# A change to a kernel

A Trainium2 kernel in Tile for eight cores. Each change is traced through the code before it is run; then its result is given, and at the end why.

## The inputs

From the reference program:

~~~python
kernel_name = 'mk_flamingo_gated_d1_seqx_r4_1289a8'
~~~

The reference program's inputs, by name, type and shape, before any split over the cores:

~~~text
x: bfloat16 [32, 128, 256]
ctx_1024: bfloat16 [32, 128, 256]
g_xattn: bfloat16 [1]
g_ffn: bfloat16 [1]
L0_xattn_w: bfloat16 [1, 1, 256]
L0_xattn_u: bfloat16 [1, 1, 256]
L0_ffn_clip_x: bfloat16 [1]
L0_ffn_clip_down: bfloat16 [1]
L0_ffn_w_gate: bfloat16 [704, 256]
L0_ffn_w_up: bfloat16 [704, 256]
L0_ffn_w_down: bfloat16 [256, 704]
~~~

## The kernel

This version passes the check below.

~~~python
from concourse import mybir
import concourse.bass as bass
from concourse.replica_groups import CoreAddress, get_dma_mask_from_physical, logical_to_physical_core_id
MESH = ("core_a", "core_b", "hbm")
F32 = mybir.dt.float32
BF = mybir.dt.bfloat16
F16 = mybir.dt.float16
ALU = mybir.AluOpType
AF = mybir.ActivationFunctionType
AX = mybir.AxisListType
POOL = mybir.EngineType.Pool
G = [list(range(8))]
MAGIC = 1536.0
EPS = 1e-5
def input_shard_spec():
    return {
        "x": (MESH, None, None),
        "ctx_1024": (None, None, MESH),
        "L0_xattn_w": (None, None, MESH),
        "L0_xattn_u": (None, None, MESH),
        "L0_ffn_w_gate": (MESH, None),
        "L0_ffn_w_up": (MESH, None),
        "L0_ffn_w_down": (MESH, None),
    }
def peers(arm):
    base = arm.logical - arm.logical % 8
    me = arm.logical % 8
    for d in range(1, 8):
        q = (me + d) % 8
        phys = logical_to_physical_core_id(base + q, arm.node_id_4)
        yield q, CoreAddress.from_physical(phys), get_dma_mask_from_physical(arm.pa.phys, phys)
def kernel(tc, ins, outs):
    nc = tc.nc
    V, S, P, T = nc.vector, nc.scalar, nc.gpsimd, nc.tensor
    x, ctx = ins["x"], ins["ctx_1024"]
    out = outs[0]
    from contextlib import ExitStack
    E = mybir.EngineType
    with ExitStack() as es:
        es.enter_context(tc.manual_schedule(engines={E.DVE, E.Activation, E.PE, E.SP}))
        sb = es.enter_context(tc.sbuf_pool(name="sb", bufs=1))
        big = es.enter_context(tc.psum_pool(name="big", bufs=4))
        ptr = es.enter_context(tc.psum_pool(name="ptr", bufs=2))
        psm = es.enter_context(tc.psum_pool(name="psm", bufs=2))
        def t(shape, dt, name):
            return sb.tile(shape, dt, name=name)
        S.preload_act_table_set("natural_log_exp_and_others")
        wv = t([128, 32], BF, "wv")
        uv = t([128, 32], BF, "uv")
        ctxt = t([128, 32, 32], BF, "ctxt")
        xt = t([128, 4, 256], BF, "xt")
        par = t([128, 4], BF, "par")
        wgu = t([88, 2, 256], BF, "wgu")
        wd = t([32, 704], BF, "wd")
        nc.sync.dma_start(out=wv[:], in_=ins["L0_xattn_w"][:, :, :].rearrange("a b c -> (a b) c").to_broadcast([128, 32]))
        for q in range(2):
            nc.sync.dma_start(out=ctxt[:, 16 * q:16 * q + 16], in_=ctx[16 * q:16 * q + 16].rearrange("b t c -> t b c"))
        nc.sync.dma_start(out=uv[:], in_=ins["L0_xattn_u"][:, :, :].rearrange("a b c -> (a b) c").to_broadcast([128, 32]))
        for i, n in enumerate(("g_xattn", "g_ffn", "L0_ffn_clip_x", "L0_ffn_clip_down")):
            P.dma_start(out=par[:, i:i + 1], in_=ins[n][:].unsqueeze(0).to_broadcast([128, 1]))
        nc.sync.dma_start(out=xt[:], in_=x[:, :, :].rearrange("b t c -> t b c"))
        nc.sync.dma_start(out=wgu[:, 0], in_=ins["L0_ffn_w_gate"][:, :])
        nc.sync.dma_start(out=wgu[:, 1], in_=ins["L0_ffn_w_up"][:, :])
        nc.sync.dma_start(out=wd[:], in_=ins["L0_ffn_w_down"][:, :])
        dif = t([128, 128], F32, "dif")
        P.iota(dif[:], pattern=[[1, 128]], base=0, channel_multiplier=-1, allow_small_or_imprecise_dtypes=True)
        Dm = t([128, 128], F32, "Dm")
        idf = t([128, 128], F32, "idf")
        idb = t([128, 128], BF, "idb")
        idh = t([128, 128], F16, "idh")
        ones = t([1, 128], F32, "ones")
        epst = t([128, 1], F32, "epst")
        mag = t([128, 1], F32, "mag")
        h = t([128, 6, 512], BF, "h")
        dmine = t([128, 6, 32], BF, "dmine")
        V.memset(ones[:], 1.0)
        V.memset(epst[:], EPS)
        V.memset(mag[:], MAGIC)
        V.memset(dmine[64:128, 5], 0.0)
        V.memset(h[64:128, 5], 0.0)
        V.scalar_tensor_tensor(Dm[:], dif[:], -1.0, dif[:], ALU.mult, ALU.max)
        V.tensor_scalar(Dm[:], Dm[:], -1.0, 0.0, ALU.add, ALU.max)
        arg = t([128, 32, 128], F32, "arg")
        K = t([128, 32, 128], BF, "K")
        X = t([128, 2, 32, 32], BF, "X")
        X2 = t([128, 2, 32, 32], BF, "X2")
        eu = t([128, 32], F32, "eu")
        eum = t([128, 32], BF, "eum")
        def mkarg(eng, a, b):
            eng.tensor_tensor(out=arg[:, a:b], in0=Dm[:].unsqueeze(1).to_broadcast([128, b - a, 128]),
                              in1=wv[:, a:b].unsqueeze(2).to_broadcast([128, b - a, 128]), op=ALU.mult)
        def mkK(a, b):
            S.activation(K[:, a:b], arg[:, a:b], AF.Exp)
        mkarg(P, 24, 32)
        for a in (0, 4):
            mkarg(V, a, a + 4)
            mkK(a, a + 4)
        V.tensor_scalar(idf[:], dif[:], 0.0, None, ALU.is_equal)
        V.tensor_copy(idb[:], idf[:])
        mkarg(V, 8, 16)
        for q in range(2):
            S.activation(X[:, 0, 16 * q:16 * q + 16], ctxt[:, 16 * q:16 * q + 16], AF.Exp)
        mkarg(V, 16, 24)
        S.activation(eu[:], uv[:], AF.Exp)
        V.tensor_scalar(eum[:], eu[:], -1.0, None, ALU.add)
        P.tensor_tensor(out=X2[:, 0], in0=X[:, 0], in1=eum[:].unsqueeze(1).to_broadcast([128, 32, 32]), op=ALU.mult)
        V.tensor_tensor(out=X[:, 1], in0=X[:, 0], in1=ctxt[:], op=ALU.mult)
        V.tensor_tensor(out=X2[:, 1], in0=X[:, 1], in1=eum[:].unsqueeze(1).to_broadcast([128, 32, 32]), op=ALU.mult)
        V.tensor_copy(idh[:], idf[:])
        mkK(8, 16)
        pe = t([128, 4], F32, "pe")
        S.activation(pe[:, 0:2], par[:, 0:2], AF.Exp, scale=2.0)
        S.activation(pe[:, 2:4], par[:, 2:4], AF.Exp, scale=-1.0)
        mkK(24, 32)
        mkK(16, 24)
        tg = t([128, 2], F32, "tg")
        sc = t([128, 2], F32, "sc")
        V.tensor_scalar(pe[:], pe[:], 1.0, None, ALU.add)
        V.reciprocal(pe[:], pe[:])
        V.tensor_scalar(tg[:], pe[:, 0:2], -2.0, 1.0, ALU.mult, ALU.add)
        V.tensor_scalar(sc[:], pe[:, 2:4], 1.0 / 127.0, None, ALU.mult)
        wkv = t([128, 32, 32], BF, "wkv")
        wmx = t([88, 2], F32, "wmx")
        wiv = t([88, 2], F32, "wiv")
        dmx = t([32, 1], F32, "dmx")
        div = t([32, 1], F32, "div")
        dsc = t([32, 1], F32, "dsc")
        st = t([128, 4, 6], F32, "st")
        mv = t([128, 4, 2], F32, "mv")
        rs = t([128, 4], F32, "rs")
        nrs = t([128, 4], F32, "nrs")
        mrs = t([128, 4], F32, "mrs")
        banks = {}
        def bank(g):
            ps = big.tile([128, 8, 2, 32], F32, name="bank")
            for c in range(8):
                T.matmul(ps[:, c], K[:, 8 * g + c], X[:, :, :, 8 * g + c], start=c == 0, stop=False, skip_group_check=True)
            T.matmul(ps[:].rearrange("p c j b -> p (c j) b"), idb[:], X2[:, :, :, 8 * g:8 * g + 8].rearrange("p j b c -> p c j b"), start=False, stop=True, skip_group_check=True)
            lnd = t([128, 8, 32], F32, f"lnd{g}")
            S.activation(lnd[:], ps[:, :, 0], AF.Ln)
            S.activation(lnd[:], lnd[:], AF.Exp, scale=-1.0)
            banks[g] = (ps, lnd)
        def mul(g):
            ps, lnd = banks[g]
            V.scalar_tensor_tensor(wkv[:, :, 8 * g:8 * g + 8].rearrange("p b c -> p c b"), ps[:, :, 1], tg[:, 0:1], lnd[:], ALU.mult, ALU.mult)
        for g in (0, 1, 3, 2):
            bank(g)
        V.tensor_reduce(wmx[:], wgu[:], AX.X, ALU.max, apply_absolute_value=True)
        V.tensor_scalar(wmx[:], wmx[:], 1.0 / 127.0, None, ALU.mult)
        V.reciprocal(wiv[:], wmx[:])
        mul(0)
        V.tensor_reduce(dmx[:], wd[:], AX.X, ALU.max, apply_absolute_value=True)
        V.tensor_scalar(dmx[:], dmx[:], 1.0 / 127.0, None, ALU.mult)
        V.reciprocal(div[:], dmx[:])
        V.tensor_tensor(out=dsc[:], in0=dmx[:], in1=tg[:32, 1:2], op=ALU.mult)
        mul(1)
        def stats(src, st, mv, b):
            V.bn_stats(st[:, b], src[:, b])
            V.bn_aggr(mv[:, b], st[:, b])
        stats(xt, st, mv, 0)
        stats(xt, st, mv, 1)
        mul(3)
        stats(xt, st, mv, 2)
        stats(xt, st, mv, 3)
        mul(2)
        S.activation(rs[:], mv[:, :, 1], AF.Ln, bias=epst[:])
        S.activation(rs[:], rs[:], AF.Exp, scale=-0.5)
        V.tensor_scalar(nrs[:], rs[:], -1.0, None, ALU.mult)
        V.tensor_tensor(out=mrs[:], in0=mv[:, :, 0], in1=rs[:], op=ALU.mult)
        rcv = t([128, 8, 4, 32], BF, "rcv")
        with tc.collective(replica_groups=G, shared_outs=[rcv[:]], sems=2) as cc:
            r1, l1 = cc.sems
            for arm in tc.SwitchCoreId([POOL], n=128):
                me = arm.logical % 8
                tot = 0
                for q, tgt, mask in peers(arm):
                    cc.remote_dma(rcv[:, me], wkv[:, 4 * q:4 * q + 4], remote_sem=r1, local_sem=l1, pid=tgt.pnc, routing_id=tgt.rid, dma_engine_mask=mask)
                    tot += bin(mask).count("1")
                P.tensor_copy(rcv[:, me], wkv[:, 4 * me:4 * me + 4])
                cc.wait_inc(r1, tot, acquire=[rcv[:]])
                cc.wait_inc(l1, tot, acquire_for_writing=[wkv[:]])
        sg = t([128, 4, 256], F32, "sg")
        sgt = t([128, 4, 256], BF, "sgt")
        for b in range(4):
            S.activation(sg[:, b], xt[:, b], AF.Exp, scale=nrs[:, b:b + 1], bias=mrs[:, b:b + 1])
            S.activation(sg[:, b], sg[:, b], AF.Ln, bias=1.0)
            S.activation(sgt[:, b], sg[:, b], AF.Exp, scale=-1.0)
        wq = t([88, 2, 256], F16, "wq")
        wqb = t([88, 2, 256], BF, "wqb")
        dq = t([32, 704], F16, "dq")
        dqb = t([32, 704], BF, "dqb")
        for j in range(2):
            V.tensor_scalar(wq[:, j], wgu[:, j], wiv[:, j:j + 1], MAGIC, ALU.mult, ALU.add)
        for j in range(2):
            V.tensor_scalar(wqb[:, j], wq[:, j], -MAGIC, wmx[:, j:j + 1], ALU.add, ALU.mult)
        V.tensor_scalar(dq[:], wd[:], div[:], MAGIC, ALU.mult, ALU.add)
        V.tensor_scalar(dqb[:], dq[:], -MAGIC, dsc[:], ALU.add, ALU.mult)
        gmine = t([128, 2, 2, 88], BF, "gmine")
        gall = t([128, 2, 2, 8, 88], BF, "gall")
        dall = t([128, 8, 6, 32], BF, "dall")
        pt = ptr.tile([128, 544], BF, name="tr")
        for ht in range(2):
            for j in range(2):
                o = (ht * 2 + j) * 88
                T.transpose(pt[:, o:o + 88], wqb[:, j, 128 * ht:128 * ht + 128], idb[:88, :88])
        for k in range(6):
            n = 128 if k < 5 else 64
            T.transpose(pt[:n, 352 + 32 * k:352 + 32 * k + 32], dqb[:, 128 * k:128 * k + n], idb[:32, :32])
        V.tensor_copy(gmine[:].rearrange("p a b c -> p (a b c)"), pt[:, 0:352])
        V.tensor_copy(dmine[:, 0:5].rearrange("p a b -> p (a b)"), pt[:, 352:512])
        V.tensor_copy(dmine[:64, 5], pt[:64, 512:544])
        with tc.collective(replica_groups=G, shared_outs=[gall[:], dall[:]], sems=2) as cc:
            r2, l2 = cc.sems
            for arm in tc.SwitchCoreId([POOL], n=128):
                me = arm.logical % 8
                tot = 0
                for q, tgt, mask in peers(arm):
                    kw = dict(remote_sem=r2, local_sem=l2, pid=tgt.pnc, routing_id=tgt.rid, dma_engine_mask=mask)
                    for ht in range(2):
                        for j in range(2):
                            cc.remote_dma(gall[:, ht, j, me], gmine[:, ht, j], **kw)
                    cc.remote_dma(dall[:, me], dmine[:], **kw)
                    tot += 5 * bin(mask).count("1")
                P.tensor_copy(gall[:, :, :, me].rearrange("p a b c -> p (a b) c"), gmine[:].rearrange("p a b c -> p (a b) c"))
                P.tensor_copy(dall[:, me], dmine[:])
                cc.wait_inc(r2, tot, acquire=[gall[:], dall[:]])
                cc.wait_inc(l2, tot, acquire_for_writing=[gmine[:], dmine[:]])
        fin = t([128, 8, 4, 256], BF, "fin")
        for r in range(1, 8):
            P.memset(fin[:, r].bitcast(F32), 0.0)
        x1 = t([128, 4, 256], BF, "x1")
        yy = t([128, 4, 256], BF, "yy")
        st2 = t([128, 4, 6], F32, "st2")
        mv2 = t([128, 4, 2], F32, "mv2")
        rs2 = t([128, 4], F32, "rs2")
        xn = t([128, 4, 256], F16, "xn")
        m1 = t([128, 4], F32, "m1")
        m1r = t([128, 1], F32, "m1r")
        pT = [ptr.tile([128, 512], F16, name="tr") for _ in range(2)]
        def xnorm(a):
            S.activation(rs2[:, a:a + 2], mv2[:, a:a + 2, 1], AF.Ln, bias=epst[:])
            S.activation(rs2[:, a:a + 2], rs2[:, a:a + 2], AF.Exp, scale=-0.5)
            for b in (a, a + 1):
                V.tensor_scalar(xn[:, b], x1[:, b], mv2[:, b, 0:1], rs2[:, b:b + 1], ALU.subtract, ALU.mult)
                for ht in range(2):
                    T.transpose(pT[ht][:, 128 * b:128 * b + 128], xn[:, b, 128 * ht:128 * ht + 128], idh[:])
        def front(b):
            V.tensor_tensor(out=yy[:, b].rearrange("p (r c) -> p r c", r=8), in0=sgt[:, b].rearrange("p (r c) -> p r c", r=8), in1=rcv[:, :, b], op=ALU.mult)
            V.tensor_tensor(out=x1[:, b], in0=xt[:, b], in1=yy[:, b], op=ALU.add)
            stats(x1, st2, mv2, b)
        front(0)
        front(1)
        front(2)
        xnorm(0)
        front(3)
        V.tensor_reduce(m1[:, 0:2], xn[:, 0:2], AX.X, ALU.max, apply_absolute_value=True)
        xnorm(2)
        S.preload_act_table_set("silu_and_others")
        V.tensor_reduce(m1[:, 2:4], xn[:, 2:4], AX.X, ALU.max, apply_absolute_value=True)
        V.tensor_reduce(m1r[:], m1[:], AX.X, ALU.max)
        ids = [t([128, 128], F32, f"ids{i}") for i in range(2)]
        def allmax(m, i):
            pq = psm.tile([1, 128], F32, name="sm")
            T.matmul(pq[:], m[:], ids[i][:], start=True, stop=True)
            s1 = t([1, 1], F32, f"s1{i}")
            s8 = t([1, 8], F32, f"s8{i}")
            V.tensor_reduce(s1[:], pq[:], AX.X, ALU.max)
            with tc.collective(replica_groups=G, shared_outs=[s8[:]], sems=1) as cc:
                (r,) = cc.sems
                inc = cc.remote_dma_broadcast_einops(s8[:], s1[:], remote_sem=r, repeat="R p f -> S p (R f)")
                cc.wait_inc(r, inc, acquire=[s8[:]])
            pb = psm.tile([128, 8], F32, name="sm")
            T.matmul(pb[:], ones[:], s8[:], start=True, stop=True)
            mm = t([128, 1], F32, f"mm{i}")
            iv = t([128, 1], F32, f"iv{i}")
            V.tensor_reduce(mm[:], pb[:], AX.X, ALU.max)
            V.reciprocal(iv[:], mm[:])
            return mm, iv
        for i in range(2):
            P.tensor_tensor(out=ids[i][:], in0=idf[:], in1=sc[:, i:i + 1].to_broadcast([128, 128]), op=ALU.mult)
        sx, ix = allmax(m1r, 0)
        xq = t([128, 2, 512], F16, "xq")
        xqT = t([128, 2, 512], BF, "xqT")
        V.tensor_scalar(xq[:, 0], pT[0][:], ix[:], MAGIC, ALU.mult, ALU.add)
        S.activation(xq[:, 1], pT[1][:], AF.Identity, scale=ix[:], bias=mag[:])
        for ht in range(2):
            V.tensor_scalar(xq[:, ht], xq[:, ht], MAGIC + 127.0, MAGIC - 128.0, ALU.min, ALU.max)
            V.tensor_scalar(xqT[:, ht], xq[:, ht], -MAGIC, None, ALU.add)
        m2k = t([128, 6], F32, "m2k")
        gv = gall[:].rearrange("p a b r c -> p a b (r c)")
        NP = 4
        for k in range(6):
            M = 128 if k < 5 else 64
            pgu = []
            for j in range(2):
                pg = big.tile([128, 512], F32, name="bank")
                for ht in range(2):
                    T.matmul(pg[:M], gv[:, ht, j, 128 * k:128 * k + M], xqT[:, ht], start=ht == 0, stop=ht == 1)
                pgu.append(pg)
            sgk = t([128, 512], F32, f"sgk{k}")
            S.activation(sgk[:M], pgu[0][:M], AF.Silu, scale=sx[:M])
            V.scalar_tensor_tensor(h[:M, k], pgu[1][:M], sx[:M], sgk[:M], ALU.mult, ALU.mult)
            if k > 0:
                V.tensor_reduce(m2k[:, k - 1:k], h[:, k - 1], AX.X, ALU.max, apply_absolute_value=True)
        V.tensor_reduce(m2k[:, 5:6], h[:, 5], AX.X, ALU.max, apply_absolute_value=True)
        m2 = t([128, 1], F32, "m2")
        V.tensor_reduce(m2[:], m2k[:], AX.X, ALU.max)
        sh, ih = allmax(m2, 1)
        hq = t([128, 6, 512], F16, "hq")
        hb = t([128, 6, 512], BF, "hb")
        hs = [slice(128 * b, 128 * b + 128) for b in range(4)]
        V.tensor_scalar(hq[:, :, hs[0]], h[:, :, hs[0]], ih[:], MAGIC, ALU.mult, ALU.add)
        for b in range(1, 4):
            S.activation(hq[:, :, hs[b]], h[:, :, hs[b]], AF.Identity, scale=ih[:], bias=mag[:])
        def quant(b):
            V.tensor_scalar(hq[:, :, hs[b]], hq[:, :, hs[b]], MAGIC + 127.0, MAGIC - 128.0, ALU.min, ALU.max)
            V.tensor_scalar(hb[:, :, hs[b]], hq[:, :, hs[b]], -MAGIC, None, ALU.add)
        quant(0)
        for b in range(4):
            po = big.tile([128, 256], F32, name="bank")
            for k in range(6):
                n = 128 if k < 5 else 64
                T.matmul(po[:].rearrange("p (r c) -> p r c", r=8), hb[:n, k, hs[b]], dall[:n, :, k], start=k == 0, stop=k == 5)
            if b < 3:
                quant(b + 1)
            V.scalar_tensor_tensor(fin[:, 0, b], po[:], sh[:], x1[:, b], ALU.mult, ALU.add)
        with tc.collective(replica_groups=G, shared_outs=[fin[:, 1:]], sems=5) as cc:
            rr, l5 = cc.sems[:4], cc.sems[4]
            for arm in tc.SwitchCoreId([POOL], n=128):
                me = arm.logical % 8
                if me == 0:
                    cc.wait_entry_barrier(synchronizes=[fin[:, 1:]])
                    tot = 0
                    for q, tgt, mask in peers(arm):
                        tot += bin(mask).count("1")
                    for b in range(4):
                        cc.wait_inc(rr[b], tot, acquire=[fin[:, 1:, b]])
                else:
                    for b in range(4):
                        for q, tgt, mask in peers(arm):
                            if q == 0:
                                cc.remote_dma(fin[:, me, b], fin[:, 0, b], remote_sem=rr[b], local_sem=l5, pid=tgt.pnc, routing_id=tgt.rid, dma_engine_mask=mask)
                                n = bin(mask).count("1")
                    cc.wait_inc(l5, 4 * n, acquire_for_writing=[fin[:, 0]])
        for b in range(4):
            nc.sync.dma_start(out=out[:, :, :].rearrange("(r f) t c -> f t r c", f=4)[b], in_=fin[:, :, b])
~~~

## The check

Each version is built for the chip and then run in the instruction-level simulator with its race detector on. The run must end, and the outputs must be finite and agree with the reference within bounds. A version can fail by a data race, a semaphore race, a deadlock, NaN or inf, wrong values, a read of memory that it has not written, or a refusal by the build. The simulator fills memory that was never written with NaN and refuses most reads of bytes that still belong to an earlier tile. Tile gives a tile its slot at its first write; tiles of one tag take their slots in the order in which the code first writes them, while other ready work may be reordered; a deadlock over slots is found when the kernel is built.

## Change 1, to the kernel above

~~~diff
--- before.py
+++ after.py
@@ -25,8 +25,8 @@
 def peers(arm):
     base = arm.logical - arm.logical % 8
     me = arm.logical % 8
-    for d in range(1, 8):
-        q = (me + d) % 8
+    for d in (4, 5, 6, 7, 1, 2, 3):
+        q = d < 4 and me // 4 * 4 + (me + d) % 4 or (me // 4 * 4 + 4) % 8 + (me + d) % 4
         phys = logical_to_physical_core_id(base + q, arm.node_id_4)
         yield q, CoreAddress.from_physical(phys), get_dma_mask_from_physical(arm.pa.phys, phys)
 def kernel(tc, ins, outs):
@@ -45,6 +45,8 @@
         def t(shape, dt, name):
             return sb.tile(shape, dt, name=name)
         S.preload_act_table_set("natural_log_exp_and_others")
+        dif = t([128, 128], F32, "dif")
+        P.iota(dif[:], pattern=[[1, 128]], base=0, channel_multiplier=-1, allow_small_or_imprecise_dtypes=True)
         wv = t([128, 32], BF, "wv")
         uv = t([128, 32], BF, "uv")
         ctxt = t([128, 32, 32], BF, "ctxt")
@@ -57,13 +59,11 @@
             nc.sync.dma_start(out=ctxt[:, 16 * q:16 * q + 16], in_=ctx[16 * q:16 * q + 16].rearrange("b t c -> t b c"))
         nc.sync.dma_start(out=uv[:], in_=ins["L0_xattn_u"][:, :, :].rearrange("a b c -> (a b) c").to_broadcast([128, 32]))
         for i, n in enumerate(("g_xattn", "g_ffn", "L0_ffn_clip_x", "L0_ffn_clip_down")):
-            P.dma_start(out=par[:, i:i + 1], in_=ins[n][:].unsqueeze(0).to_broadcast([128, 1]))
+            S.dma_start(out=par[:, i:i + 1], in_=ins[n][:].unsqueeze(0).to_broadcast([128, 1]))
         nc.sync.dma_start(out=xt[:], in_=x[:, :, :].rearrange("b t c -> t b c"))
         nc.sync.dma_start(out=wgu[:, 0], in_=ins["L0_ffn_w_gate"][:, :])
         nc.sync.dma_start(out=wgu[:, 1], in_=ins["L0_ffn_w_up"][:, :])
         nc.sync.dma_start(out=wd[:], in_=ins["L0_ffn_w_down"][:, :])
-        dif = t([128, 128], F32, "dif")
-        P.iota(dif[:], pattern=[[1, 128]], base=0, channel_multiplier=-1, allow_small_or_imprecise_dtypes=True)
         Dm = t([128, 128], F32, "Dm")
         idf = t([128, 128], F32, "idf")
         idb = t([128, 128], BF, "idb")
@@ -95,31 +95,34 @@
         for a in (0, 4):
             mkarg(V, a, a + 4)
             mkK(a, a + 4)
-        V.tensor_scalar(idf[:], dif[:], 0.0, None, ALU.is_equal)
-        V.tensor_copy(idb[:], idf[:])
-        mkarg(V, 8, 16)
         for q in range(2):
             S.activation(X[:, 0, 16 * q:16 * q + 16], ctxt[:, 16 * q:16 * q + 16], AF.Exp)
+        S.activation(eu[:], uv[:], AF.Exp)
+        mkK(24, 32)
+        mkarg(V, 8, 16)
+        V.tensor_scalar(idf[:], dif[:], 0.0, None, ALU.is_equal)
         mkarg(V, 16, 24)
-        S.activation(eu[:], uv[:], AF.Exp)
+        V.tensor_copy(idb[:], idf[:])
+        for q in range(2):
+            V.tensor_tensor(out=X[:, 1, 16 * q:16 * q + 16], in0=X[:, 0, 16 * q:16 * q + 16], in1=ctxt[:, 16 * q:16 * q + 16], op=ALU.mult)
         V.tensor_scalar(eum[:], eu[:], -1.0, None, ALU.add)
-        P.tensor_tensor(out=X2[:, 0], in0=X[:, 0], in1=eum[:].unsqueeze(1).to_broadcast([128, 32, 32]), op=ALU.mult)
-        V.tensor_tensor(out=X[:, 1], in0=X[:, 0], in1=ctxt[:], op=ALU.mult)
-        V.tensor_tensor(out=X2[:, 1], in0=X[:, 1], in1=eum[:].unsqueeze(1).to_broadcast([128, 32, 32]), op=ALU.mult)
+        for j in range(2):
+            V.tensor_tensor(out=X2[:, j], in0=X[:, j], in1=eum[:].unsqueeze(1).to_broadcast([128, 32, 32]), op=ALU.mult)
         V.tensor_copy(idh[:], idf[:])
         mkK(8, 16)
         pe = t([128, 4], F32, "pe")
         S.activation(pe[:, 0:2], par[:, 0:2], AF.Exp, scale=2.0)
         S.activation(pe[:, 2:4], par[:, 2:4], AF.Exp, scale=-1.0)
-        mkK(24, 32)
         mkK(16, 24)
         tg = t([128, 2], F32, "tg")
         sc = t([128, 2], F32, "sc")
         V.tensor_scalar(pe[:], pe[:], 1.0, None, ALU.add)
         V.reciprocal(pe[:], pe[:])
-        V.tensor_scalar(tg[:], pe[:, 0:2], -2.0, 1.0, ALU.mult, ALU.add)
+        V.tensor_scalar(tg[:, 0:1], pe[:, 0:1], -1.0, 0.5, ALU.mult, ALU.add)
+        V.tensor_scalar(tg[:, 1:2], pe[:, 1:2], -2.0, 1.0, ALU.mult, ALU.add)
         V.tensor_scalar(sc[:], pe[:, 2:4], 1.0 / 127.0, None, ALU.mult)
-        wkv = t([128, 32, 32], BF, "wkv")
+        wkv = t([128, 4, 32, 8], BF, "wkv")
+        rcv = t([128, 4, 8, 4, 8], BF, "rcv")
         wmx = t([88, 2], F32, "wmx")
         wiv = t([88, 2], F32, "wiv")
         dmx = t([32, 1], F32, "dmx")
@@ -128,71 +131,73 @@
         st = t([128, 4, 6], F32, "st")
         mv = t([128, 4, 2], F32, "mv")
         rs = t([128, 4], F32, "rs")
-        nrs = t([128, 4], F32, "nrs")
         mrs = t([128, 4], F32, "mrs")
         banks = {}
+        ORD = (0, 3, 1, 2)
         def bank(g):
             ps = big.tile([128, 8, 2, 32], F32, name="bank")
             for c in range(8):
                 T.matmul(ps[:, c], K[:, 8 * g + c], X[:, :, :, 8 * g + c], start=c == 0, stop=False, skip_group_check=True)
             T.matmul(ps[:].rearrange("p c j b -> p (c j) b"), idb[:], X2[:, :, :, 8 * g:8 * g + 8].rearrange("p j b c -> p c j b"), start=False, stop=True, skip_group_check=True)
-            lnd = t([128, 8, 32], F32, f"lnd{g}")
-            S.activation(lnd[:], ps[:, :, 0], AF.Ln)
-            S.activation(lnd[:], lnd[:], AF.Exp, scale=-1.0)
-            banks[g] = (ps, lnd)
+            banks[g] = (ps, t([128, 8, 32], F32, f"lnd{g}"))
+        def ln(g):
+            S.activation(banks[g][1][:], banks[g][0][:, :, 0], AF.Ln)
+        def ex(g):
+            S.activation(banks[g][1][:], banks[g][1][:], AF.Exp, scale=-1.0)
         def mul(g):
             ps, lnd = banks[g]
-            V.scalar_tensor_tensor(wkv[:, :, 8 * g:8 * g + 8].rearrange("p b c -> p c b"), ps[:, :, 1], tg[:, 0:1], lnd[:], ALU.mult, ALU.mult)
-        for g in (0, 1, 3, 2):
+            V.scalar_tensor_tensor(wkv[:, g].rearrange("p b c -> p c b"), ps[:, :, 1], tg[:, 0:1], lnd[:], ALU.mult, ALU.mult)
+        for g in ORD:
             bank(g)
-        V.tensor_reduce(wmx[:], wgu[:], AX.X, ALU.max, apply_absolute_value=True)
-        V.tensor_scalar(wmx[:], wmx[:], 1.0 / 127.0, None, ALU.mult)
-        V.reciprocal(wiv[:], wmx[:])
-        mul(0)
-        V.tensor_reduce(dmx[:], wd[:], AX.X, ALU.max, apply_absolute_value=True)
-        V.tensor_scalar(dmx[:], dmx[:], 1.0 / 127.0, None, ALU.mult)
-        V.reciprocal(div[:], dmx[:])
-        V.tensor_tensor(out=dsc[:], in0=dmx[:], in1=tg[:32, 1:2], op=ALU.mult)
-        mul(1)
+        ln(0), ln(3), ex(0), ex(3), ln(1), ln(2), ex(1), ex(2)
         def stats(src, st, mv, b):
             V.bn_stats(st[:, b], src[:, b])
             V.bn_aggr(mv[:, b], st[:, b])
-        stats(xt, st, mv, 0)
-        stats(xt, st, mv, 1)
-        mul(3)
-        stats(xt, st, mv, 2)
-        stats(xt, st, mv, 3)
+        V.tensor_reduce(wmx[:], wgu[:], AX.X, ALU.max, apply_absolute_value=True)
+        mul(0)
+        V.tensor_scalar(wmx[:], wmx[:], 1.0 / 127.0, None, ALU.mult)
+        for b in range(4):
+            V.bn_stats(st[:, b], xt[:, b])
+            if b == 1:
+                mul(3)
+            if b == 2:
+                V.reciprocal(wiv[:], wmx[:])
+        for b in range(4):
+            V.bn_aggr(mv[:, b], st[:, b])
+        P.tensor_scalar(rs[:], mv[:, :, 1], EPS, -0.5, ALU.add, ALU.pow)
+        mul(1)
         mul(2)
-        S.activation(rs[:], mv[:, :, 1], AF.Ln, bias=epst[:])
-        S.activation(rs[:], rs[:], AF.Exp, scale=-0.5)
-        V.tensor_scalar(nrs[:], rs[:], -1.0, None, ALU.mult)
-        V.tensor_tensor(out=mrs[:], in0=mv[:, :, 0], in1=rs[:], op=ALU.mult)
-        rcv = t([128, 8, 4, 32], BF, "rcv")
+        P.tensor_scalar(rs[:], rs[:], 0.5, None, ALU.mult)
+        V.scalar_tensor_tensor(mrs[:], mv[:, :, 0], -1.0, rs[:], ALU.mult, ALU.mult)
         with tc.collective(replica_groups=G, shared_outs=[rcv[:]], sems=2) as cc:
             r1, l1 = cc.sems
             for arm in tc.SwitchCoreId([POOL], n=128):
                 me = arm.logical % 8
                 tot = 0
-                for q, tgt, mask in peers(arm):
-                    cc.remote_dma(rcv[:, me], wkv[:, 4 * q:4 * q + 4], remote_sem=r1, local_sem=l1, pid=tgt.pnc, routing_id=tgt.rid, dma_engine_mask=mask)
-                    tot += bin(mask).count("1")
-                P.tensor_copy(rcv[:, me], wkv[:, 4 * me:4 * me + 4])
+                for g in ORD:
+                    for q, tgt, mask in peers(arm):
+                        cc.remote_dma(rcv[:, g, me], wkv[:, g, 4 * q:4 * q + 4], remote_sem=r1, local_sem=l1, pid=tgt.pnc, routing_id=tgt.rid, dma_engine_mask=mask)
+                        tot += bin(mask).count("1")
+                for g in ORD:
+                    P.tensor_copy(rcv[:, g, me], wkv[:, g, 4 * me:4 * me + 4])
                 cc.wait_inc(r1, tot, acquire=[rcv[:]])
                 cc.wait_inc(l1, tot, acquire_for_writing=[wkv[:]])
-        sg = t([128, 4, 256], F32, "sg")
-        sgt = t([128, 4, 256], BF, "sgt")
+        S.preload_act_table_set("silu_and_others")
+        th = t([128, 4, 256], BF, "th")
         for b in range(4):
-            S.activation(sg[:, b], xt[:, b], AF.Exp, scale=nrs[:, b:b + 1], bias=mrs[:, b:b + 1])
-            S.activation(sg[:, b], sg[:, b], AF.Ln, bias=1.0)
-            S.activation(sgt[:, b], sg[:, b], AF.Exp, scale=-1.0)
+            S.activation(th[:, b], xt[:, b], AF.Tanh, scale=rs[:, b:b + 1], bias=mrs[:, b:b + 1])
+        V.tensor_reduce(dmx[:], wd[:], AX.X, ALU.max, apply_absolute_value=True)
         wq = t([88, 2, 256], F16, "wq")
         wqb = t([88, 2, 256], BF, "wqb")
         dq = t([32, 704], F16, "dq")
         dqb = t([32, 704], BF, "dqb")
         for j in range(2):
             V.tensor_scalar(wq[:, j], wgu[:, j], wiv[:, j:j + 1], MAGIC, ALU.mult, ALU.add)
+        V.tensor_scalar(dmx[:], dmx[:], 1.0 / 127.0, None, ALU.mult)
         for j in range(2):
             V.tensor_scalar(wqb[:, j], wq[:, j], -MAGIC, wmx[:, j:j + 1], ALU.add, ALU.mult)
+        V.reciprocal(div[:], dmx[:])
+        V.tensor_tensor(out=dsc[:], in0=dmx[:], in1=tg[:32, 1:2], op=ALU.mult)
         V.tensor_scalar(dq[:], wd[:], div[:], MAGIC, ALU.mult, ALU.add)
         V.tensor_scalar(dqb[:], dq[:], -MAGIC, dsc[:], ALU.add, ALU.mult)
         gmine = t([128, 2, 2, 88], BF, "gmine")
@@ -209,25 +214,27 @@
         V.tensor_copy(gmine[:].rearrange("p a b c -> p (a b c)"), pt[:, 0:352])
         V.tensor_copy(dmine[:, 0:5].rearrange("p a b -> p (a b)"), pt[:, 352:512])
         V.tensor_copy(dmine[:64, 5], pt[:64, 512:544])
-        with tc.collective(replica_groups=G, shared_outs=[gall[:], dall[:]], sems=2) as cc:
-            r2, l2 = cc.sems
+        with tc.collective(replica_groups=G, shared_outs=[gall[:], dall[:]], sems=3) as cc:
+            r2, r3, l2 = cc.sems
             for arm in tc.SwitchCoreId([POOL], n=128):
                 me = arm.logical % 8
                 tot = 0
-                for q, tgt, mask in peers(arm):
-                    kw = dict(remote_sem=r2, local_sem=l2, pid=tgt.pnc, routing_id=tgt.rid, dma_engine_mask=mask)
-                    for ht in range(2):
-                        for j in range(2):
-                            cc.remote_dma(gall[:, ht, j, me], gmine[:, ht, j], **kw)
-                    cc.remote_dma(dall[:, me], dmine[:], **kw)
-                    tot += 5 * bin(mask).count("1")
+                for i in range(2):
+                    for q, tgt, mask in peers(arm):
+                        kw = dict(local_sem=l2, pid=tgt.pnc, routing_id=tgt.rid, dma_engine_mask=mask)
+                        if i == 0:
+                            for ht in range(2):
+                                for j in range(2):
+                                    cc.remote_dma(gall[:, ht, j, me], gmine[:, ht, j], remote_sem=r2, **kw)
+                        else:
+                            cc.remote_dma(dall[:, me], dmine[:], remote_sem=r3, **kw)
+                            tot += bin(mask).count("1")
                 P.tensor_copy(gall[:, :, :, me].rearrange("p a b c -> p (a b) c"), gmine[:].rearrange("p a b c -> p (a b) c"))
                 P.tensor_copy(dall[:, me], dmine[:])
-                cc.wait_inc(r2, tot, acquire=[gall[:], dall[:]])
-                cc.wait_inc(l2, tot, acquire_for_writing=[gmine[:], dmine[:]])
+                cc.wait_inc(r2, 4 * tot, acquire=[gall[:]])
+                cc.wait_inc(r3, tot, acquire=[dall[:]])
+                cc.wait_inc(l2, 5 * tot, acquire_for_writing=[gmine[:], dmine[:]])
         fin = t([128, 8, 4, 256], BF, "fin")
-        for r in range(1, 8):
-            P.memset(fin[:, r].bitcast(F32), 0.0)
         x1 = t([128, 4, 256], BF, "x1")
         yy = t([128, 4, 256], BF, "yy")
         st2 = t([128, 4, 6], F32, "st2")
@@ -237,31 +244,48 @@
         m1 = t([128, 4], F32, "m1")
         m1r = t([128, 1], F32, "m1r")
         pT = [ptr.tile([128, 512], F16, name="tr") for _ in range(2)]
-        def xnorm(a):
-            S.activation(rs2[:, a:a + 2], mv2[:, a:a + 2, 1], AF.Ln, bias=epst[:])
-            S.activation(rs2[:, a:a + 2], rs2[:, a:a + 2], AF.Exp, scale=-0.5)
-            for b in (a, a + 1):
-                V.tensor_scalar(xn[:, b], x1[:, b], mv2[:, b, 0:1], rs2[:, b:b + 1], ALU.subtract, ALU.mult)
-                for ht in range(2):
-                    T.transpose(pT[ht][:, 128 * b:128 * b + 128], xn[:, b, 128 * ht:128 * ht + 128], idh[:])
-        def front(b):
-            V.tensor_tensor(out=yy[:, b].rearrange("p (r c) -> p r c", r=8), in0=sgt[:, b].rearrange("p (r c) -> p r c", r=8), in1=rcv[:, :, b], op=ALU.mult)
+        nmr = t([128, 2], F32, "nmr")
+        def split(ap):
+            return ap.rearrange("p (r g c) -> p r g c", r=8, g=4)
+        def f1(b):
+            V.scalar_tensor_tensor(split(yy[:, b]), split(th[:, b]), 1.0, rcv[:, :, :, b].rearrange("p g r c -> p r g c"), ALU.add, ALU.mult)
+        def f2(b):
             V.tensor_tensor(out=x1[:, b], in0=xt[:, b], in1=yy[:, b], op=ALU.add)
-            stats(x1, st2, mv2, b)
-        front(0)
-        front(1)
-        front(2)
-        xnorm(0)
-        front(3)
-        V.tensor_reduce(m1[:, 0:2], xn[:, 0:2], AX.X, ALU.max, apply_absolute_value=True)
-        xnorm(2)
-        S.preload_act_table_set("silu_and_others")
-        V.tensor_reduce(m1[:, 2:4], xn[:, 2:4], AX.X, ALU.max, apply_absolute_value=True)
+        def f3(b):
+            V.bn_stats(st2[:, b], x1[:, b])
+        def f4(b):
+            V.bn_aggr(mv2[:, b], st2[:, b])
+        def rstd(a):
+            P.tensor_scalar(rs2[:, a:a + 2], mv2[:, a:a + 2, 1], EPS, -0.5, ALU.add, ALU.pow)
+        def tr(b):
+            for ht in range(2):
+                T.transpose(pT[ht][:, 128 * b:128 * b + 128], xn[:, b, 128 * ht:128 * ht + 128], idh[:])
+        def warm(n, a, tag):
+            d = big.tile([128, 512], F32, name="bank")
+            for i in range(n):
+                T.matmul(d[:], idb[:], x1[:, a:a + 2].rearrange("p b c -> p (b c)"), start=True, stop=True, skip_group_check=True)
+        f1(0), f1(1), f2(0), f2(1), f3(0), f3(1), f4(0), f1(2), f4(1)
+        rstd(0)
+        f1(3), f2(2), f2(3), f3(2), f3(3), f4(2)
+        V.scalar_tensor_tensor(nmr[:], mv2[:, 0:2, 0], -1.0, rs2[:, 0:2], ALU.mult, ALU.mult)
+        f4(3)
+        rstd(2)
+        for b in range(2):
+            S.activation(xn[:, b], x1[:, b], AF.Identity, scale=rs2[:, b:b + 1], bias=nmr[:, b:b + 1])
+            tr(b)
+        warm(3, 0, "a")
+        V.tensor_reduce(m1[:, 0:1], xn[:, 0], AX.X, ALU.max, apply_absolute_value=True)
+        for b in range(2, 4):
+            V.tensor_scalar(xn[:, b], x1[:, b], mv2[:, b, 0:1], rs2[:, b:b + 1], ALU.subtract, ALU.mult)
+            tr(b)
+        warm(4, 2, "b")
+        V.tensor_reduce(m1[:, 1:4], xn[:, 1:4], AX.X, ALU.max, apply_absolute_value=True)
         V.tensor_reduce(m1r[:], m1[:], AX.X, ALU.max)
         ids = [t([128, 128], F32, f"ids{i}") for i in range(2)]
-        def allmax(m, i):
+        def allmax(m, i, nw):
             pq = psm.tile([1, 128], F32, name="sm")
             T.matmul(pq[:], m[:], ids[i][:], start=True, stop=True)
+            warm(nw, 0, f"w{i}")
             s1 = t([1, 1], F32, f"s1{i}")
             s8 = t([1, 8], F32, f"s8{i}")
             V.tensor_reduce(s1[:], pq[:], AX.X, ALU.max)
@@ -278,7 +302,7 @@
             return mm, iv
         for i in range(2):
             P.tensor_tensor(out=ids[i][:], in0=idf[:], in1=sc[:, i:i + 1].to_broadcast([128, 128]), op=ALU.mult)
-        sx, ix = allmax(m1r, 0)
+        sx, ix = allmax(m1r, 0, 3)
         xq = t([128, 2, 512], F16, "xq")
         xqT = t([128, 2, 512], BF, "xqT")
         V.tensor_scalar(xq[:, 0], pT[0][:], ix[:], MAGIC, ALU.mult, ALU.add)
@@ -305,7 +329,7 @@
         V.tensor_reduce(m2k[:, 5:6], h[:, 5], AX.X, ALU.max, apply_absolute_value=True)
         m2 = t([128, 1], F32, "m2")
         V.tensor_reduce(m2[:], m2k[:], AX.X, ALU.max)
-        sh, ih = allmax(m2, 1)
+        sh, ih = allmax(m2, 1, 5)
         hq = t([128, 6, 512], F16, "hq")
         hb = t([128, 6, 512], BF, "hb")
         hs = [slice(128 * b, 128 * b + 128) for b in range(4)]
@@ -324,6 +348,7 @@
             if b < 3:
                 quant(b + 1)
             V.scalar_tensor_tensor(fin[:, 0, b], po[:], sh[:], x1[:, b], ALU.mult, ALU.add)
+        pid = nc.sync.partition_id()
         with tc.collective(replica_groups=G, shared_outs=[fin[:, 1:]], sems=5) as cc:
             rr, l5 = cc.sems[:4], cc.sems[4]
             for arm in tc.SwitchCoreId([POOL], n=128):
@@ -342,5 +367,6 @@
                                 cc.remote_dma(fin[:, me, b], fin[:, 0, b], remote_sem=rr[b], local_sem=l5, pid=tgt.pnc, routing_id=tgt.rid, dma_engine_mask=mask)
                                 n = bin(mask).count("1")
                     cc.wait_inc(l5, 4 * n, acquire_for_writing=[fin[:, 0]])
-        for b in range(4):
+        with tc.If(pid == 0):
+          for b in range(4):
             nc.sync.dma_start(out=out[:, :, :].rearrange("(r f) t c -> f t r c", f=4)[b], in_=fin[:, :, b])
~~~

### Trace

1. Hunks in order.
 - `peers`: new order of `d`, new formula for `q`; it feeds all three `peers` collectives (r1/l1; r2/r3/l2; rr/l5).
 - `dif`/iota moves to the front of the Pool stream; the `par` loads go from Pool to ACT.
 - Front part: `mkK(24, 32)` moves earlier, X[:,1] is made in halves, X2[:,0] goes from Pool to VectorE.
 - `tg[:, 0:1]` is now half the old gate; `wkv` becomes [128,4,32,8] and `rcv` [128,4,8,4,8].
 - `bank` is split into `bank`, `ln`, `ex`; order ORD = (0,3,1,2).
 - `rs` comes from a Pool power; `nrs`, `sg`, `sgt` go; `th` by Tanh comes in.
 - Collective 1 sends 28 slices per core instead of 7.
 - Collective 2 splits its receive semaphore into r2 and r3.
 - The `fin` memsets go; `front`/`xnorm` become f1..f4, `rstd`, `tr`, `warm`.
 - The output DMAs go under `tc.If(pid == 0)`.

2. `peers`. The line is `q = d < 4 and me // 4 * 4 + (me + d) % 4 or (me // 4 * 4 + 4) % 8 + (me + d) % 4`. Python reads it as `((d < 4) and A) or B`, so B is taken also when A equals 0. Can A be 0? It needs me // 4 == 0 and (me + d) % 4 == 0 with d in 1..3.
 - me = 0: d = 4,5,6,7 gives 4,5,6,7; d = 1,2,3 gives A = 1,2,3. All seven peers appear once.
 - me = 1: d = 4..7 gives 5,6,7,4; d = 1 gives 2; d = 2 gives 3; d = 3 gives A = 0, so B = 4 + 0 = 4. The list is 5,6,7,4,2,3,4.
 - me = 2: d = 4..7 gives 6,7,4,5; d = 1 gives 3; d = 2 gives A = 0, hence 4; d = 3 gives 1. Core 4 is there twice, core 0 is absent.
 - me = 3: d = 4..7 gives 7,4,5,6; d = 1 gives A = 0, hence 4; then 1,2. Same defect.
 - me = 5: d = 4..7 gives B = 0 + 1,2,3,0; d = 1..3 gives 6,7,4. A is at least 4 there, so cores 4..7 are right.
 Thus cores 1, 2 and 3 never address core 0 and address core 4 twice.

3. What this does to collective 1. On core 0, `tot += bin(mask).count("1")` runs over seven peers and four groups, 28 terms. Increments that reach r1 on core 0 come only from cores 4..7: 4 senders times 4 groups, 16 transfers. If each mask had m bits, the wait is for 28m and the semaphore stops at 16m. The mask sizes are not printed; could larger masks from cores 4..7 make up the 12 missing transfers? That would need the incoming masks to exceed the outgoing ones by just that amount, while in the passing code the same symmetrical count closes with each pair once. Then `cc.wait_inc(r1, tot, acquire=[rcv[:]])` on core 0 is not met. Collective 2 does not increment that r1: it uses its own semaphores.

4. Core 4, the other side. It gets 10 × 4 transfers while its `tot` covers 28. `rcv[:, g, 1]`, `rcv[:, g, 2]` and `rcv[:, g, 3]` are each written twice by transfers from one sender, with the same source `wkv[:, g, 16:20]`. The Trainium skill's DMA page says that two DMAs on one queue are not ordered in their writes, so the double write is unordered, with equal values. The wait for 28 units can be met by 28 of 40 units, so a surplus increment can stand in for one still missing. These are a possible race report and a semaphore race beside the hang.

5. The final gather, same generator. On cores 1..3 `if q == 0:` is never true, so nothing is sent and `n` is not set there. It is not unbound: in the same function `n = 128 if k < 5 else 64` last left 64. Arm 1 therefore waits for 4 × 64 on l5 with no transfer at all, and core 0 would wait on rr[b] for seven senders with four. Collective 2 has the same shortage on core 0: r2 gets 16 of 28 transfers.

6. Front part. `mkarg` reads Dm, which VectorE makes from `dif` after the iota. Is X[:,0] written before the X[:,1] halves? Both ACT Exp calls precede them in the text and Tile adds the wait. `mkK(24, 32)` reads arg[:, 24:32], written by `mkarg(P, 24, 32)` above it. Each reader has its writer.

7. Gate algebra. The old gate is tanh(g) = 1 − 2·pe, the new is 0.5 − pe, half of it. sigmoid(z) = 0.5·(1 + tanh(z/2)), and f1 forms (th + 1)·rcv. `rs` is halved on Pool, and `mrs` = −mean·rs/2, so the Tanh argument is z/2. The product agrees with the former `sgt * rcv`.

8. Layout. `wkv[:, g, 4 * q:4 * q + 4]` is [128,4,8], as is `rcv[:, g, me]`. f1 reads `rcv[:, :, :, b]`, [128,4,8,8] over g, r, c, turned to r, g, c; `split(yy)` views 256 as 8·4·8. Column 32r + 8g + c agrees with the old c index 8g + c.

9. PSUM. `big` has 4 banks, `ptr` 2, `psm` 2: eight. The four `bank` tiles are read by `ln` and `mul` before the warm tiles need slots; `warm` writes full banks with start=True from x1 and idb, both written. x1[:, 2:4] for the second `warm` is written by f2(2), f2(3) earlier. `warm` tiles have no reader, which frees them after the last matmul.

10. `fin` without memsets. Would an output DMA read NaN? It is under `pid == 0`, and core 0 would take fin[:, 1:] from seven senders; only the missing sends of step 2 leave rows 1..3 unwritten, behind a wait that does not open. Pool power and `tensor_scalar` use SBUF operands only, so the rule against GpSimd in PSUM holds.

11. Weighing. Steps 6 to 10 close. The fault is the `and/or` line: for cores 1..3 the true answer 0 counts as false. The certain effect is in the first collective: core 0 waits for increments that no core sends, on every schedule. The doubled transfers to core 4 are the rival finding and could be reported as a data race or semaphore race while the run goes on. The forecast is that the run stops in a deadlock, with core 0 held at its r1 wait.

Verdict before the run: it deadlocks (chance of passing: 3 in 100).

### Result

The version was refused by the build.

~~~text
AssertionError: tensor_scalar on nc.gpsimd: op0=add and op1=pow must each be one of bypass, add, subtract, mult, max, min, is_equal, is_gt, is_ge, is_le, is_lt, the Pool engine's TENSOR_SCALAR op set (neuron-cc: NCC_IXCG966 "Instruction engine check failed (Pool)"; a bit-vector op pair is a Vector-engine-only form there, NCC_IBIR766). not_equal and the bit-vector ops run on nc.vector.tensor_scalar; divide, pow, mod and abs_max on neither engine's tensor_scalar
~~~

## Trying a fix

The build refuses a `tensor_scalar` on `nc.gpsimd` with `op0=add` and `op1=pow`: `pow` is outside Pool's set, and the message excludes it on VectorE's `tensor_scalar` too. Change 1 wrote that pair twice: for `rs` from `mv[:, :, 1]`, and in `rstd` for `rs2`. The first is built first. The Pool halving of `rs` uses only `mult` and may stay. A repair has to supply (variance + EPS) to the power -0.5 on ScalarE, as the passing kernel did by Ln with `epst` and Exp with scale -0.5. `rstd` now follows the silu preload, so the natural-log set must return before `rstd(0)` and silu after `rstd(2)`. Separately, step 2 holds: the `and/or` line in `peers` misroutes cores 1 to 3 and needs a true conditional.

~~~diff
--- before.py
+++ after.py
@@ -27,5 +27,5 @@
     me = arm.logical % 8
     for d in (4, 5, 6, 7, 1, 2, 3):
-        q = d < 4 and me // 4 * 4 + (me + d) % 4 or (me // 4 * 4 + 4) % 8 + (me + d) % 4
+        q = (me // 4 * 4 if d < 4 else (me // 4 * 4 + 4) % 8) + (me + d) % 4
         phys = logical_to_physical_core_id(base + q, arm.node_id_4)
         yield q, CoreAddress.from_physical(phys), get_dma_mask_from_physical(arm.pa.phys, phys)
@@ -165,5 +165,6 @@
         for b in range(4):
             V.bn_aggr(mv[:, b], st[:, b])
-        P.tensor_scalar(rs[:], mv[:, :, 1], EPS, -0.5, ALU.add, ALU.pow)
+        S.activation(rs[:], mv[:, :, 1], AF.Ln, bias=epst[:])
+        S.activation(rs[:], rs[:], AF.Exp, scale=-0.5)
         mul(1)
         mul(2)
@@ -257,5 +258,6 @@
             V.bn_aggr(mv2[:, b], st2[:, b])
         def rstd(a):
-            P.tensor_scalar(rs2[:, a:a + 2], mv2[:, a:a + 2, 1], EPS, -0.5, ALU.add, ALU.pow)
+            S.activation(rs2[:, a:a + 2], mv2[:, a:a + 2, 1], AF.Ln, bias=epst[:])
+            S.activation(rs2[:, a:a + 2], rs2[:, a:a + 2], AF.Exp, scale=-0.5)
         def tr(b):
             for ht in range(2):
@@ -266,4 +268,5 @@
                 T.matmul(d[:], idb[:], x1[:, a:a + 2].rearrange("p b c -> p (b c)"), start=True, stop=True, skip_group_check=True)
         f1(0), f1(1), f2(0), f2(1), f3(0), f3(1), f4(0), f1(2), f4(1)
+        S.preload_act_table_set("natural_log_exp_and_others")
         rstd(0)
         f1(3), f2(2), f2(3), f3(2), f3(3), f4(2)
@@ -271,4 +274,5 @@
         f4(3)
         rstd(2)
+        S.preload_act_table_set("silu_and_others")
         for b in range(2):
             S.activation(xn[:, b], x1[:, b], AF.Identity, scale=rs2[:, b:b + 1], bias=nmr[:, b:b + 1])
~~~

Both powers are gone, and Ln and Exp stand after the variances and before their readers, so the ordered ScalarE stream forms no cycle. `peers` now yields each of the seven other cores once, so the counts of all three collectives balance. The risks lie in parts that the refusal hid: the four-dimensional `f1` operands, the output DMAs under `tc.If`, unwritten outputs on other cores, and the bf16 Tanh rounding. A pass is more likely than not. Chance of passing: 70 in 100.

The patched version was refused by the build.

~~~text
AssertionError: scalar_tensor_tensor: in1 lowers to [[1024, 128], [32, 8], [256, 4], [1, 8]], which has 3 free dimensions of more than one element; the compiler back end takes at most two besides the partition dimension (contiguous dimensions merge: slice or rearrange the operand so that they do, or issue one scalar_tensor_tensor per outer index) (the compiler back end: "ScalarTensorTensor instruction requires 2D or 3D inputs")
~~~

### A second try, on top of the first

The `pow` refusal is gone; a second fault that it hid now shows. The message names `in1` of a `scalar_tensor_tensor`: steps 32, 256 and 1 with counts 8, 4 and 8. That is `rcv[:, :, :, b].rearrange("p g r c -> p r g c")` in `f1`. In `rcv`, [128, 4, 8, 4, 8], one g spans 8·4·8 = 256 elements and one r spans 4·8 = 32, so r, g and c do not merge, and three free dimensions exceed the limit of two. Change 1 set it off by moving g outside r. A repair that keeps the `scalar_tensor_tensor` has to present two: fixing g leaves r and c for every operand. This keeps the contiguous landing blocks of the per-group sends. `mul`, `mrs` and `nmr` have at most two.

~~~diff
--- before.py
+++ after.py
@@ -250,5 +250,6 @@
             return ap.rearrange("p (r g c) -> p r g c", r=8, g=4)
         def f1(b):
-            V.scalar_tensor_tensor(split(yy[:, b]), split(th[:, b]), 1.0, rcv[:, :, :, b].rearrange("p g r c -> p r g c"), ALU.add, ALU.mult)
+            for g in range(4):
+                V.scalar_tensor_tensor(split(yy[:, b])[:, :, g], split(th[:, b])[:, :, g], 1.0, rcv[:, g, :, b], ALU.add, ALU.mult)
         def f2(b):
             V.tensor_tensor(out=x1[:, b], in0=xt[:, b], in1=yy[:, b], op=ALU.add)
~~~

With g fixed, all three tensor operands are [128, 8, 8]: steps 32 and 1 in `yy`, `th` and `rcv`, so the limit is met. The four values of g cover the columns 32r + 8g + c once each, before `f2(b)` reads them in VectorE's order. Still untested are the output DMAs under `tc.If`, the outputs that other cores leave unwritten, and the Tanh rounding. These weigh against an otherwise closed case. Chance of passing: 66 in 100.

The patched version passed the check.

The run confirms that no build rule refuses the patched version and that simulated values, races and waits pass; it was not run on a chip. The two patches together cure both refusals. They give up the Pool power for `rs` and `rs2`, and `f1` issues four instructions per b. That a repair "has to supply" the root on ScalarE is not shown: the run shows that Ln and Exp there suffice. "the natural-log set must return" is unproven: no run left out the two added preloads. The new `q` line in `peers` was never tested alone.

## Why change 1 failed

Two build rules decide the case; both come from the messages. The first: an op has to be in the set of its instruction on its engine, and Pool's `tensor_scalar` lacks the power. Before the change ScalarE made both reciprocal roots by Ln and Exp, so no power op was asked of any engine.

The second: `scalar_tensor_tensor` takes at most two free dimensions of more than one element after contiguous ones merge. Before the change `rcv` was [128, 8, 4, 32] and was read by a `tensor_tensor` as `rcv[:, :, b]`, with two free dimensions. The per-group layout split the 32 columns into g and c with r between them, so they no longer merge.

The `and/or` line of `peers` is a third fault, in the code and not in a message. Before the change `q = (me + d) % 8` had no truth test, so a peer number of 0 was as good as any other.

On a chip. The build refuses this version, so no program exists and nothing reaches a chip.

The trace in hindsight. Step 10 went wrong. It dismissed the new calls with "Pool power and `tensor_scalar` use SBUF operands only", which tests memory and never asks whether `ALU.pow` is allowed in that instruction on that engine. The op list itself appears only in the message.

Step 8 checked the shapes and columns of `f1` rightly, but not how many free dimensions the reordered `rcv` operand keeps for that instruction.

Step 2 holds on the `and/or` line. The build stopped before it could show, and the patched version mends it, so its effect was never run. Step 11 was wrong to say that steps 6 to 10 close and to forecast a deadlock in the run.

Step 11's "held at its r1 wait" is also wrong: `wait_inc` by default executes nothing, and later accesses of the acquired buffers, and the kernel's end, wait. Step 5's 64 holds only for an arm traced before any arm has set `n`; a later arm inherits a mask count.

To carry over. When a change moves a formula to another engine or reorders a layout, check each instruction against the ops that it accepts on that engine and the free dimensions that its operands may keep, before tracing semaphores; in this case `pow` is refused in `tensor_scalar`, and a third free dimension in `scalar_tensor_tensor`.
